# Slot pools for the normalised token tiles and the streaming token tiles in a fused scan and mixture-of-experts kernel

A Trainium2 kernel in Tile, reviewed for correctness before it was run.

## The reference

~~~python
import numpy as np
import jax
import jax.numpy as jnp
def _softmax(x, axis=-1):
    return jax.nn.softmax(x, axis=axis)
def _gelu(x):
    return jax.nn.gelu(x, approximate=True)
def _silu(x):
    return jax.nn.silu(x)
def _sigmoid(x):
    return jax.nn.sigmoid(x)
def _layernorm(x, axis=-1, eps=1e-05):
    m = jnp.mean(x, axis=axis, keepdims=True)
    v = jnp.var(x, axis=axis, keepdims=True)
    return (x - m) / jnp.sqrt(v + eps)
def _scatter_add(tgt, idx, src, axis=0):
    return tgt.at[idx].add(src)
def _segment_sum(src, seg, n):
    return jax.ops.segment_sum(src, seg, n)
kernel_name = 'mk_prb_d1_jaxref_r4_7eaeff'
def setup_inputs(seed: int=0):
    np.random.seed(seed)
    _w = jnp.asarray
    def _L0_attn_setup():
        import jax, jax.numpy as jnp
        import numpy as np
        EPS = 1e-12
        def _l2norm(t, axis=-1):
            return t / jnp.maximum(jnp.linalg.norm(t, axis=axis, keepdims=True), EPS)
        def _selective_scan(u, delta, A, Bm, Cm, D):
            uT = u.transpose(2, 0, 1)
            dT = delta.transpose(2, 0, 1)
            BT = Bm.transpose(2, 0, 1)
            CT = Cm.transpose(2, 0, 1)
            h0 = jnp.zeros(u.shape[:2] + (A.shape[1],), u.dtype)
            def step(h, inp):
                u_t, d_t, b_t, c_t = inp
                dA = jnp.exp(d_t[..., None] * A)
                h = dA * h + (d_t * u_t)[..., None] * b_t[:, None, :]
                y = jnp.einsum('bdn,bn->bd', h, c_t)
                return (h, y)
            _, ys = jax.lax.scan(step, h0, (uT, dT, BT, CT))
            y = ys.transpose(1, 2, 0)
            return y + D[None, :, None] * u
        key = jax.random.key(seed)
        ks = jax.random.split(key, 8)
        B, N, d_inner, d_state, dt_rank, K = (8, 512, 256, 16, 32, 8)
        x = jax.random.normal(ks[0], (B, N, d_inner), jnp.float32)
        means = jax.random.normal(ks[1], (K, d_inner), jnp.float32)
        prompt_weight = jax.random.normal(ks[2], (d_state, d_inner), jnp.float32) * d_inner ** (-0.5)
        x_proj_weight = jax.random.normal(ks[3], (dt_rank + 2 * d_state, d_inner), jnp.float32) * d_inner ** (-0.5)
        dt_init_std = dt_rank ** (-0.5)
        dt_projs_weight = jax.random.uniform(ks[4], (d_inner, dt_rank), jnp.float32, -dt_init_std, dt_init_std)
        dt = jnp.exp(jax.random.uniform(ks[5], (d_inner,), jnp.float32) * (np.log(0.1) - np.log(0.001)) + np.log(0.001))
        dt = jnp.clip(dt, 0.0001, None)
        dt_projs_bias = dt + jnp.log(-jnp.expm1(-dt))
        A_logs = jnp.log(jnp.broadcast_to(jnp.arange(1, d_state + 1, dtype=jnp.float32), (d_inner, d_state)))
        Ds = jnp.ones((d_inner,), jnp.float32)
        return {'x': x, 'means': means, 'prompt_weight': prompt_weight, 'x_proj_weight': x_proj_weight, 'dt_projs_weight': dt_projs_weight, 'dt_projs_bias': dt_projs_bias, 'A_logs': A_logs, 'Ds': Ds}
    _L0_attn_in = _L0_attn_setup()
    def _L0_ffn_setup():
        import jax, jax.numpy as jnp
        import numpy as np
        B, S, D = (4, 512, 256)
        E, H, TOP_K = (8, 512, 2)
        key = jax.random.key(seed)
        k_x, k_g, k_w1, k_w2, k_w3 = jax.random.split(key, 5)
        s_d = 1.0 / np.sqrt(D)
        s_h = 1.0 / np.sqrt(H)
        return {'x': jax.random.normal(k_x, (B, S, D), dtype=jnp.float32), 'w_gate': jax.random.normal(k_g, (D, E), dtype=jnp.float32) * s_d, 'w1': jax.random.normal(k_w1, (E, D, H), dtype=jnp.float32) * s_d, 'w3': jax.random.normal(k_w3, (E, D, H), dtype=jnp.float32) * s_d, 'w2': jax.random.normal(k_w2, (E, H, D), dtype=jnp.float32) * s_h}
    _L0_ffn_in = _L0_ffn_setup()
    _d = {'L0_attn_x': _L0_attn_in['x'], 'L0_attn_means': _L0_attn_in['means'], 'L0_attn_prompt_weight': _L0_attn_in['prompt_weight'], 'L0_attn_x_proj_weight': _L0_attn_in['x_proj_weight'], 'L0_attn_dt_projs_weight': _L0_attn_in['dt_projs_weight'], 'L0_attn_dt_projs_bias': _L0_attn_in['dt_projs_bias'], 'L0_attn_A_logs': _L0_attn_in['A_logs'], 'L0_attn_Ds': _L0_attn_in['Ds'], 'L0_ffn_w_gate': _L0_ffn_in['w_gate'], 'L0_ffn_w1': _L0_ffn_in['w1'], 'L0_ffn_w3': _L0_ffn_in['w3'], 'L0_ffn_w2': _L0_ffn_in['w2']}
    _x0 = _d['L0_attn_x']
    _d['L0_attn_x'] = jax.random.normal(jax.random.fold_in(jax.random.key(seed), 1), (2, 2048, 256), dtype=_x0.dtype)
    del _x0
    return _d
def reference(L0_attn_x, L0_attn_means, L0_attn_prompt_weight, L0_attn_x_proj_weight, L0_attn_dt_projs_weight, L0_attn_dt_projs_bias, L0_attn_A_logs, L0_attn_Ds, L0_ffn_w_gate, L0_ffn_w1, L0_ffn_w3, L0_ffn_w2):
    def _L0_attn_ref(x, means, prompt_weight, x_proj_weight, dt_projs_weight, dt_projs_bias, A_logs, Ds):
        import jax, jax.numpy as jnp
        import numpy as np
        EPS = 1e-12
        def _l2norm(t, axis=-1):
            return t / jnp.maximum(jnp.linalg.norm(t, axis=axis, keepdims=True), EPS)
        def _selective_scan(u, delta, A, Bm, Cm, D):
            uT = u.transpose(2, 0, 1)
            dT = delta.transpose(2, 0, 1)
            BT = Bm.transpose(2, 0, 1)
            CT = Cm.transpose(2, 0, 1)
            h0 = jnp.zeros(u.shape[:2] + (A.shape[1],), u.dtype)
            def step(h, inp):
                u_t, d_t, b_t, c_t = inp
                dA = jnp.exp(d_t[..., None] * A)
                h = dA * h + (d_t * u_t)[..., None] * b_t[:, None, :]
                y = jnp.einsum('bdn,bn->bd', h, c_t)
                return (h, y)
            _, ys = jax.lax.scan(step, h0, (uT, dT, BT, CT))
            y = ys.transpose(1, 2, 0)
            return y + D[None, :, None] * u
        dt_rank = dt_projs_weight.shape[1]
        d_state = A_logs.shape[1]
        scores = jnp.einsum('bnd,kd->bnk', _l2norm(x), _l2norm(means))
        buckets = jnp.argmax(jax.lax.stop_gradient(scores), axis=-1)
        sort_idx = jnp.argsort(buckets, axis=-1, stable=True)
        inv_idx = jnp.argsort(sort_idx, axis=-1)
        xs = jnp.take_along_axis(x, sort_idx[..., None], axis=1)
        b_sorted = jnp.take_along_axis(buckets, sort_idx, axis=1)
        cluster_prompts = means @ prompt_weight.T
        prompt = cluster_prompts[b_sorted]
        u = xs.transpose(0, 2, 1)
        x_dbl = jnp.einsum('bdl,cd->bcl', u, x_proj_weight)
        dts = x_dbl[:, :dt_rank]
        Bm = x_dbl[:, dt_rank:dt_rank + d_state]
        Cm = x_dbl[:, dt_rank + d_state:] + prompt.transpose(0, 2, 1)
        delta = jax.nn.softplus(jnp.einsum('brl,dr->bdl', dts, dt_projs_weight) + dt_projs_bias[None, :, None])
        A = -jnp.exp(A_logs)
        y = _selective_scan(u, delta, A, Bm, Cm, Ds)
        y = y.transpose(0, 2, 1)
        out = jnp.take_along_axis(y, inv_idx[..., None], axis=1)
        return out
    def _L0_ffn_ref(x, w_gate, w1, w3, w2):
        import jax, jax.numpy as jnp
        import numpy as np
        B, S, D = (4, 512, 256)
        E, H, TOP_K = (8, 512, 2)
        bsz, seq_len, embed_dim = x.shape
        xt = x.reshape(-1, embed_dim)
        T = xt.shape[0]
        logits = xt @ w_gate
        top_logits, sel = jax.lax.top_k(logits, TOP_K)
        probs = jax.nn.softmax(top_logits, axis=-1).astype(x.dtype)
        h = jax.nn.silu(jnp.einsum('td,edh->eth', xt, w1)) * jnp.einsum('td,edh->eth', xt, w3)
        y = jnp.einsum('eth,ehd->etd', h, w2)
        t_idx = jnp.arange(T)
        yk = y[sel.T, t_idx[None, :], :]
        out = jnp.einsum('ktd,tk->td', yk, probs)
        return out.reshape(bsz, seq_len, embed_dim)
    x = L0_attn_x
    xn = _layernorm(x, axis=-1)
    x = x + _L0_attn_ref(xn, L0_attn_means, L0_attn_prompt_weight, L0_attn_x_proj_weight, L0_attn_dt_projs_weight, L0_attn_dt_projs_bias, L0_attn_A_logs, L0_attn_Ds) + _L0_ffn_ref(xn, L0_ffn_w_gate, L0_ffn_w1, L0_ffn_w3, L0_ffn_w2)
    return x
_drawn_inputs = setup_inputs
def setup_inputs(seed=0):
    import zlib
    import numpy as np
    out = dict(_drawn_inputs(seed))
    spreads = {'L0_attn_Ds': (1.0, 0.2)}
    factors = {}
    for name, (base, spread) in spreads.items():
        noise = np.random.default_rng([zlib.crc32(name.encode()), seed]).standard_normal(out[name].shape)
        drawn = base * np.exp(spread * noise) if base else spread * noise
        out[name] = jnp.asarray(drawn.astype(out[name].dtype))
    for name, factor in factors.items():
        out[name] = (out[name] * factor).astype(out[name].dtype)
    return out
~~~

## The kernel before

This version deadlocked:

~~~text
DeadlockException: Deadlock detected!
Tile xn_580 (needed by I-581, InstTensorScalarPtr from kernel.py::203) is waiting for a slot of tag 'tok' of pool 'tok' (bufs=6); all of that tag's slots are held by xn_249, xn_274, xn_299, xn_324, xn_530, xn_555.
If the tiles on a line above must be live at the same time, raise bufs= for their tag or give some of them another tag.
  line 571, in kernel: with tile.TileContext(nc) as tc:
~~~

~~~python
from contextlib import ExitStack
import concourse.bass as bass
import concourse.tile as tile
from concourse import mybir
from concourse._compat import with_exitstack
from concourse.ap import dram_disjoint_views
from concourse.masks import make_identity, make_upper_triangular
F32 = mybir.dt.float32
I32 = mybir.dt.int32
AF = mybir.ActivationFunctionType
ALU = mybir.AluOpType
AX = mybir.AxisListType
PSUM = bass.MemoryType.PSUM
DRAM = bass.MemoryType.DRAM
P = 128
CH = 512
LN_EPS = 1e-5
NORM_EPS_SQ = 1e-24
LOWEST = -3.0e38
LOG1P = (
    1.0, -0.4999989, 0.33329666, -0.24951167, 0.19661018,
    -0.15263274, 0.105329506, -0.056269526, 0.019487686, -0.0031639994,
)
@with_exitstack
def scan_moe_kernel(
    ctx: ExitStack,
    tc: tile.TileContext,
    x: bass.AP,
    means: bass.AP,
    prompt_wT: bass.AP,
    x_proj_wT: bass.AP,
    dt_wT: bass.AP,
    dt_bias: bass.AP,
    a_logs: bass.AP,
    ds_: bass.AP,
    w_gate: bass.AP,
    w_all: bass.AP,
    out: bass.AP,
):
    nc = tc.nc
    B, L, D = x.shape
    K = means.shape[0]
    NS = prompt_wT.shape[1]
    R = dt_wT.shape[0]
    E = w_gate.shape[1]
    H = w_all.shape[2] // (3 * D // P)
    J = L // P
    ND = D // P
    NH = H // P
    NCH = L // CH
    JC = CH // P
    XP = R + 2 * NS
    TS = 256
    TI = TS // P
    NT = (2 * B * L - E) // TS + E
    BJ = B * J
    assert K == E == 8 and R == 32 and L % CH == 0 and H == CH
    cst = ctx.enter_context(tc.tile_pool(name="cst", bufs=1))
    tok = ctx.enter_context(tc.tile_pool(name="tok", bufs=6))
    sml = ctx.enter_context(tc.tile_pool(name="sml", bufs=1))
    prep = ctx.enter_context(tc.tile_pool(name="prep", bufs=2))
    scn = ctx.enter_context(tc.tile_pool(name="scn", bufs=2))
    wts = ctx.enter_context(tc.tile_pool(name="wts", bufs=2))
    ffn = ctx.enter_context(tc.tile_pool(name="ffn", bufs=2))
    ps_h = ctx.enter_context(tc.tile_pool(name="ps_h", bufs=2, space=PSUM))
    ps_y = ctx.enter_context(tc.tile_pool(name="ps_y", bufs=2, space=PSUM))
    ps_m = ctx.enter_context(tc.tile_pool(name="ps_m", bufs=2, space=PSUM))
    dram = ctx.enter_context(tc.tile_pool(name="dram", bufs=1, space=DRAM))
    acc = [cst.tile([P, J, D], F32, name=f"acc{b}") for b in range(B)]
    xnT = cst.tile([P, ND, L], F32, name="xnT")
    lg_all = cst.tile([P, BJ, E], F32, name="lg_all")
    prob = [cst.tile([P, BJ], F32, name=f"prob{k}") for k in range(2)]
    slot = [cst.tile([P, BJ], I32, name=f"slot{k}") for k in range(2)]
    tile_e = cst.tile([P, NT], I32, name="tile_e")
    pos = [cst.tile([P, J], I32, name=f"pos{b}") for b in range(B)]
    first = [cst.tile([K, 1], F32, name=f"first{b}") for b in range(B)]
    last = [cst.tile([K, 1], F32, name=f"last{b}") for b in range(B)]
    xs_d = [nc.dram_tensor(f"xs{b}", [L, D], F32, kind="Internal").ap() for b in range(B)]
    xg_d = nc.dram_tensor("xg", [NT * TS, D], F32, kind="Internal").ap()
    yg_d = dram.tile([NT * TS, D], F32, name="yg")
    ys_d = [dram.tile([L, D], F32, name=f"ys{b}") for b in range(B)]
    bc_d = [
        [dram.tile([2 * NS, CH], F32, name=f"bc{b}_{c}") for c in range(NCH)] for b in range(B)
    ]
    def load_x(b: int):
        rows = x[b].rearrange("(p j) d -> p j d", j=J)
        for j0 in range(0, J, JC):
            nc.sync.dma_start(acc[b][:, j0 : j0 + JC, :], rows[:, j0 : j0 + JC, :])
    load_x(0)
    ident = cst.tile([P, P], F32, name="ident")
    make_identity(nc, ident)
    before = cst.tile([P, P], F32, name="before")
    make_upper_triangular(nc, before, val=1.0, diag=False)
    ones = cst.tile([P, P], F32, name="ones")
    nc.vector.memset(ones, 1.0)
    idx_l = cst.tile([P, BJ, K], F32, name="idx_l")
    nc.gpsimd.iota(
        idx_l, pattern=[[0, BJ], [1, K]], base=-K, channel_multiplier=0,
        allow_small_or_imprecise_dtypes=True,
    )
    idx_m = cst.tile([P, K, J], F32, name="idx_m")
    nc.gpsimd.iota(
        idx_m, pattern=[[1, K], [0, J]], base=-K, channel_multiplier=0,
        allow_small_or_imprecise_dtypes=True,
    )
    keep = cst.tile([P, K, J], F32, name="keep")
    nc.vector.memset(keep, 1.0)
    nc.vector.memset(keep[:, :, 0:1], 0.0)
    keep2 = cst.tile([P, E, BJ], F32, name="keep2")
    nc.vector.memset(keep2, 1.0)
    nc.vector.memset(keep2[:, :, 0:1], 0.0)
    idx_t = cst.tile([P, NT], F32, name="idx_t")
    nc.gpsimd.iota(
        idx_t, pattern=[[1, NT]], base=0, channel_multiplier=0,
        allow_small_or_imprecise_dtypes=True,
    )
    zrow = cst.tile([P, D], F32, name="zrow")
    nc.vector.memset(zrow, 0.0)
    mrow = scn.tile([K, D], F32, tag="da", name="mrow")
    nc.sync.dma_start(mrow, means)
    rhs16 = cst.tile([P, ND, K + E], F32, name="rhs16")
    nc.sync.dma_start(rhs16[:, :, K:], w_gate.rearrange("(h p) e -> p h e", p=P))
    pwT = cst.tile([P, ND, NS], F32, name="pwT")
    nc.sync.dma_start(pwT, prompt_wT.rearrange("(h p) s -> p h s", p=P))
    xpT = cst.tile([P, ND, XP], F32, name="xpT")
    nc.sync.dma_start(xpT, x_proj_wT.rearrange("(h p) c -> p h c", p=P))
    dtT = cst.tile([R, D], F32, name="dtT")
    nc.sync.dma_start(dtT, dt_wT)
    bias = cst.tile([P, ND], F32, name="bias")
    nc.sync.dma_start(bias, dt_bias)
    dcol = cst.tile([P, ND], F32, name="dcol")
    nc.sync.dma_start(dcol, ds_)
    na = cst.tile([P, ND, NS], F32, name="na")
    nc.sync.dma_start(na, a_logs)
    load_x(1)
    slots = xg_d.rearrange("(p r) d -> p r d", p=P)
    nc.scalar.dma_start(slots, zrow.unsqueeze(1).to_broadcast([P, NT * TS // P, D]))
    def rsqrt(r, v, shape):
        s = sml.tile(shape, F32, tag="rs_s", name="rs_s")
        nc.scalar.activation(s, v, AF.Sqrt)
        nc.vector.reciprocal(r, s)
        t = sml.tile(shape, F32, tag="rs_t", name="rs_t")
        nc.vector.tensor_mul(t, v, r)
        nc.vector.tensor_mul(t, t, r)
        nc.vector.tensor_scalar(t, t, -0.5, 1.5, ALU.mult, ALU.add)
        nc.vector.tensor_mul(r, r, t)
    msq = cst.tile([K, 1], F32, name="msq")
    mjunk = scn.tile([K, D], F32, tag="hs", name="mjunk")
    nc.scalar.activation(mjunk, mrow, AF.Square, accum_out=msq)
    nc.vector.tensor_scalar_max(msq, msq, NORM_EPS_SQ)
    mr = cst.tile([K, 1], F32, name="mr")
    rsqrt(mr, msq, [K, 1])
    mn = scn.tile([K, D], F32, tag="bu", name="mn")
    nc.vector.tensor_scalar(mn, mrow, mr, None, ALU.mult)
    mT = cst.tile([P, ND, K], F32, name="mT")
    for h in range(ND):
        pt = ps_m.tile([P, 2, K], F32, tag="m", name="pt_m")
        nc.tensor.transpose(pt[:, 0, :], mn[:, h * P : (h + 1) * P], ident[:K, :K])
        nc.tensor.transpose(pt[:, 1, :], mrow[:, h * P : (h + 1) * P], ident[:K, :K])
        nc.vector.tensor_copy(rhs16[:, h, 0:K], pt[:, 0, :])
        nc.vector.tensor_copy(mT[:, h, :], pt[:, 1, :])
    cp = cst.tile([K, XP], F32, name="cp")
    nc.vector.memset(cp, 0.0)
    pc = ps_m.tile([K, NS], F32, tag="m", name="pc")
    for h in range(ND):
        nc.tensor.matmul(pc, lhsT=mT[:, h, :], rhs=pwT[:, h, :], start=h == 0, stop=h == ND - 1)
    nc.vector.tensor_copy(cp[:, R + NS :], pc)
    def over(v, last_dim):
        return v.unsqueeze(2).to_broadcast([P, v.shape[1], last_dim])
    def first_of_max(v, tag):
        n = v.shape[1]
        m = sml.tile([P, n], F32, tag=f"m{tag}", name="fm_m")
        nc.vector.tensor_reduce(m, v, AX.X, ALU.max)
        c = sml.tile([P, n, K], F32, tag="fm_c", name="fm_c")
        nc.vector.tensor_tensor(c, v, over(m, K), ALU.is_equal)
        nc.vector.tensor_mul(c, c, idx_l[:, 0:n, :])
        i = sml.tile([P, n], F32, tag=f"i{tag}", name="fm_i")
        nc.vector.tensor_reduce(i, c, AX.X, ALU.min)
        return m, i
    def prepare_tokens(b: int):
        nm = sml.tile([P, J], F32, tag="nm", name="nm")
        ve = sml.tile([P, J], F32, tag="ve", name="ve")
        for j0 in range(0, J, JC):
            nj = nm[:, j0 : j0 + JC]
            nc.vector.tensor_reduce(nj, acc[b][:, j0 : j0 + JC, :], AX.X, ALU.add)
            nc.vector.tensor_scalar_mul(nj, nj, -1.0 / D)
            for j in range(j0, j0 + JC):
                junk = scn.tile([P, D], F32, tag="hs", name="junk")
                nc.scalar.activation(
                    junk, acc[b][:, j, :], AF.Square, bias=nm[:, j : j + 1],
                    accum_out=ve[:, j : j + 1],
                )
        nc.vector.tensor_scalar(ve, ve, 1.0 / D, LN_EPS, ALU.mult, ALU.add)
        rstd = sml.tile([P, J], F32, tag="rstd", name="rstd")
        rsqrt(rstd, ve, [P, J])
        ssq = sml.tile([P, J], F32, tag="ssq", name="ssq")
        xns = []
        for j0 in range(0, J, JC):
            xn = tok.tile([P, JC, D], F32, tag="tok", name="xn")
            xns.append(xn)
            for i in range(JC):
                j = j0 + i
                nc.vector.tensor_scalar(
                    xn[:, i, :], acc[b][:, j, :], nm[:, j : j + 1], rstd[:, j : j + 1],
                    ALU.add, ALU.mult,
                )
                junk = scn.tile([P, D], F32, tag="hs", name="junk")
                nc.scalar.activation(junk, xn[:, i, :], AF.Square, accum_out=ssq[:, j : j + 1])
            for h in range(ND):
                pt = ps_m.tile([P, JC, P], F32, tag="m", name="pt_x")
                for i in range(JC):
                    nc.tensor.transpose(pt[:, i, :], xn[:, i, h * P : (h + 1) * P], ident)
                to = xnT[:, h, j0 * P : (j0 + JC) * P]
                if h:
                    nc.scalar.copy(to, pt.rearrange("p i t -> p (i t)"))
                else:
                    nc.vector.tensor_copy(to, pt.rearrange("p i t -> p (i t)"))
        psc = ps_m.tile([P, J, K + E], F32, tag="m", name="psc")
        for j in range(J):
            for h in range(ND):
                nc.tensor.matmul(
                    psc[:, j, :], lhsT=xnT[:, h, j * P : (j + 1) * P], rhs=rhs16[:, h, :],
                    start=h == 0, stop=h == ND - 1,
                )
        sc = sml.tile([P, J, K], F32, tag="sc", name="sc")
        nc.vector.tensor_scalar_max(ssq, ssq, NORM_EPS_SQ)
        rn = sml.tile([P, J], F32, tag="rn", name="rn")
        rsqrt(rn, ssq, [P, J])
        nc.vector.tensor_tensor(sc, psc[:, :, 0:K], over(rn, K), ALU.mult)
        nc.vector.tensor_copy(lg_all[:, b * J : (b + 1) * J, :], psc[:, :, K:])
        _, bk = first_of_max(sc, "b")
        oh = sml.tile([P, K, J], F32, tag="oh", name="oh")
        nc.vector.tensor_tensor(
            oh, idx_m, bk.unsqueeze(1).to_broadcast([P, K, J]), ALU.is_equal
        )
        cum = sml.tile([P, K, J], F32, tag="cum", name="cum")
        nc.vector.tensor_tensor_scan(
            cum.rearrange("p k j -> p (k j)"), keep.rearrange("p k j -> p (k j)"),
            oh.rearrange("p k j -> p (k j)"), 0.0, ALU.mult, ALU.add,
        )
        tot = sml.tile([P, K], F32, tag="tot", name="tot")
        nc.vector.tensor_copy(tot, cum[:, :, J - 1])
        pn = ps_m.tile([P, 2 * K + 2], F32, tag="m", name="pn")
        nc.tensor.matmul(pn[:, 0:K], lhsT=before, rhs=tot, start=True, stop=True)
        nc.tensor.matmul(pn[:, K : 2 * K], lhsT=ones, rhs=tot, start=True, stop=True)
        nc.tensor.matmul(
            pn[0:K, 2 * K : 2 * K + 1], lhsT=tot, rhs=ones[:, 0:1], start=True, stop=True
        )
        cnt = sml.tile([P, K], F32, tag="cnt", name="cnt")
        nc.vector.tensor_copy(cnt, pn[:, K : 2 * K])
        base = sml.tile([P, K], F32, tag="base", name="base")
        nc.vector.tensor_tensor_scan(base, ones[:, 0:K], cnt, 0.0, ALU.mult, ALU.add)
        nc.vector.tensor_sub(base, base, cnt)
        nc.vector.scalar_tensor_tensor(base, base, -1.0, pn[:, 0:K], ALU.add, ALU.add)
        cntT = sml.tile([K, 1], F32, tag="cntT", name="cntT")
        nc.vector.tensor_copy(cntT, pn[0:K, 2 * K : 2 * K + 1])
        po = ps_m.tile([K, 1], F32, tag="m", name="po")
        nc.tensor.matmul(po, lhsT=before[0:K, 0:K], rhs=cntT, start=True, stop=True)
        nc.vector.tensor_copy(first[b], po)
        nc.vector.tensor_add(last[b], first[b], cntT)
        nc.vector.tensor_tensor(cum, cum, over(base, J), ALU.add)
        nc.vector.tensor_mul(cum, cum, oh)
        posf = sml.tile([P, J], F32, tag="posf", name="posf")
        nc.vector.tensor_reduce(posf, cum.rearrange("p k j -> p j k"), AX.X, ALU.add)
        nc.vector.tensor_copy(pos[b], posf)
        for j, view in enumerate(dram_disjoint_views(xs_d[b], J)):
            nc.gpsimd.indirect_dma_start(
                out=view, out_offset=bass.IndirectOffsetOnAxis(ap=pos[b][:, j : j + 1], axis=0),
                in_=xns[j // JC][:, j % JC, :], in_offset=None,
            )
        return xns
    def route(xns):
        lg = lg_all
        m1, i1 = first_of_max(lg, "1")
        oh1 = sml.tile([P, BJ, E], F32, tag="oh1", name="oh1")
        nc.vector.tensor_tensor(oh1, idx_l, over(i1, E), ALU.is_equal)
        nc.vector.scalar_tensor_tensor(lg, oh1, LOWEST, lg, ALU.mult, ALU.add)
        m2, i2 = first_of_max(lg, "2")
        oh2 = sml.tile([P, BJ, E], F32, tag="oh2", name="oh2")
        nc.vector.tensor_tensor(oh2, idx_l, over(i2, E), ALU.is_equal)
        both = sml.tile([P, E, BJ], F32, tag="both", name="both")
        nc.vector.tensor_add(both.rearrange("p e j -> p j e"), oh1, oh2)
        cum = sml.tile([P, E, BJ], F32, tag="cum2", name="cum2")
        nc.vector.tensor_tensor_scan(
            cum.rearrange("p e j -> p (e j)"), keep2.rearrange("p e j -> p (e j)"),
            both.rearrange("p e j -> p (e j)"), 0.0, ALU.mult, ALU.add,
        )
        tot = sml.tile([P, E], F32, tag="tot2", name="tot2")
        nc.vector.tensor_copy(tot, cum[:, :, BJ - 1])
        pn = ps_m.tile([P, 2 * E], F32, tag="m", name="pn2")
        nc.tensor.matmul(pn[:, 0:E], lhsT=before, rhs=tot, start=True, stop=True)
        nc.tensor.matmul(pn[:, E:], lhsT=ones, rhs=tot, start=True, stop=True)
        n_i = sml.tile([P, E], I32, tag="n_i", name="n_i")
        nc.vector.tensor_scalar(n_i, pn[:, E:], float(TS - 1), None, ALU.add)
        nc.vector.tensor_scalar(
            n_i, n_i, TS.bit_length() - 1, None, ALU.logical_shift_right
        )
        nt = sml.tile([P, E], F32, tag="nt", name="nt")
        nc.vector.tensor_copy(nt, n_i)
        end = sml.tile([P, E], F32, tag="end", name="end")
        nc.vector.tensor_tensor_scan(end, ones[:, 0:E], nt, 0.0, ALU.mult, ALU.add)
        base = sml.tile([P, E], F32, tag="base2", name="base2")
        nc.vector.tensor_sub(base, end, nt)
        nc.vector.tensor_scalar(base, base, float(TS), -1.0, ALU.mult, ALU.add)
        nc.vector.tensor_add(base, base, pn[:, 0:E])
        nc.vector.tensor_tensor(cum, cum, over(base, BJ), ALU.add)
        for oh, s in ((oh1, slot[0]), (oh2, slot[1])):
            at = sml.tile([P, BJ, E], F32, tag="at", name="at_slot")
            nc.vector.tensor_mul(at, oh, cum.rearrange("p e j -> p j e"))
            sf = sml.tile([P, BJ], F32, tag="sf", name="sf")
            nc.vector.tensor_reduce(sf, at, AX.X, ALU.add)
            nc.vector.tensor_copy(s, sf)
        views = dram_disjoint_views(xg_d, 2 * BJ)
        for b in range(B):
            for j in range(J):
                for k in range(2):
                    n = b * J + j
                    nc.gpsimd.indirect_dma_start(
                        out=views[2 * n + k],
                        out_offset=bass.IndirectOffsetOnAxis(ap=slot[k][:, n : n + 1], axis=0),
                        in_=xns[b][j // JC][:, j % JC, :], in_offset=None,
                    )
        ge = sml.tile([P, NT, E], F32, tag="ge", name="ge")
        nc.vector.tensor_tensor(
            ge, over(idx_t, E), end.unsqueeze(1).to_broadcast([P, NT, E]), ALU.is_ge
        )
        te = sml.tile([P, NT], F32, tag="te", name="te")
        nc.vector.tensor_reduce(te, ge, AX.X, ALU.add)
        nc.vector.tensor_scalar_min(te, te, float(E - 1))
        nc.vector.tensor_copy(tile_e, te)
        nc.vector.tensor_sub(m2, m2, m1)
        nc.scalar.activation(prob[1], m2, AF.Exp)
        nc.vector.tensor_scalar_add(prob[0], prob[1], 1.0)
        nc.vector.reciprocal(prob[0], prob[0])
        nc.vector.tensor_mul(prob[1], prob[1], prob[0])
    xns = [prepare_tokens(b) for b in range(B)]
    route(xns)
    nc.scalar.activation(na, na, AF.Exp)
    nc.vector.tensor_scalar_mul(na, na, -1.0)
    def prepare_scan(b: int, c: int):
        xs = tok.tile([P, JC, D], F32, tag="tok", name="xs")
        nc.sync.dma_start(
            xs, xs_d[b][c * CH : (c + 1) * CH, :].rearrange("(i p) d -> p i d", p=P)
        )
        u = prep.tile([P, ND, CH], F32, tag="u", name="u")
        for h in range(ND):
            pt = ps_m.tile([P, JC, P], F32, tag="m", name="pt_u")
            for i in range(JC):
                nc.tensor.transpose(pt[:, i, :], xs[:, i, h * P : (h + 1) * P], ident)
            nc.scalar.copy(u[:, h, :], pt.rearrange("p i t -> p (i t)"))
        at = prep.tile([K, CH], F32, tag="e", name="at", bufs=1)
        nc.gpsimd.iota(
            at, pattern=[[1, CH]], base=c * CH, channel_multiplier=0,
            allow_small_or_imprecise_dtypes=True,
        )
        member = prep.tile([K, CH], F32, tag="r", name="member", bufs=1)
        nc.vector.tensor_scalar(member, at, first[b], None, ALU.is_ge)
        nc.vector.scalar_tensor_tensor(member, at, last[b], member, ALU.is_lt, ALU.mult)
        px = ps_m.tile([XP, CH], F32, tag="m", name="px")
        for h in range(ND):
            nc.tensor.matmul(px, lhsT=xpT[:, h, :], rhs=u[:, h, :], start=h == 0, stop=False)
        nc.tensor.matmul(px, lhsT=cp, rhs=member, start=False, stop=True)
        xd = prep.tile([XP, CH], F32, tag="xd", name="xd")
        nc.scalar.copy(xd, px)
        nc.sync.dma_start(bc_d[b][c], xd[R:XP, :])
        dl = prep.tile([P, ND, CH], F32, tag="dl", name="dl")
        for h in range(ND):
            pd = ps_m.tile([P, CH], F32, tag="m", name="pd")
            nc.tensor.matmul(
                pd, lhsT=dtT[:, h * P : (h + 1) * P], rhs=xd[0:R, :], start=True, stop=True
            )
            e = prep.tile([P, CH], F32, tag="e", name="e", bufs=1)
            nc.scalar.activation(e, pd, AF.Abs, bias=bias[:, h : h + 1])
            nc.scalar.activation(e, e, AF.Exp, scale=-1.0)
            r = prep.tile([P, CH], F32, tag="r", name="r", bufs=1)
            nc.scalar.activation(r, pd, AF.Relu, bias=bias[:, h : h + 1])
            d = dl[:, h, :]
            nc.vector.tensor_scalar(d, e, LOG1P[-1], None, ALU.mult)
            for k in LOG1P[-2::-1]:
                nc.vector.scalar_tensor_tensor(d, d, k, e, ALU.add, ALU.mult)
            nc.vector.tensor_add(d, d, r)
        du = prep.tile([P, ND, CH], F32, tag="du", name="du")
        nc.vector.tensor_mul(du, dl, u)
        for h in range(ND):
            nc.scalar.activation(u[:, h, :], u[:, h, :], AF.Copy, scale=dcol[:, h : h + 1])
        return u, dl, du
    carry = cst.tile([P, NS, ND], F32, name="carry")
    def scan_state(b: int, c: int, n: int, y, dl, du):
        bc = scn.tile([P, 2, CH], F32, tag="bc", name="bc", bufs=3)
        nc.sync.dma_start(
            bc, bc_d[b][c].rearrange("(t n) l -> n t l", t=2)[n].partition_broadcast(P)
        )
        for h in range(ND):
            da = scn.tile([P, CH], F32, tag="da", name="da")
            nc.scalar.activation(da, dl[:, h, :], AF.Exp, scale=na[:, h, n : n + 1])
            bu = scn.tile([P, CH], F32, tag="bu", name="bu")
            nc.vector.tensor_mul(bu, du[:, h, :], bc[:, 0, :])
            hs = scn.tile([P, CH], F32, tag="hs", name="hs")
            start = carry[:, n, h : h + 1] if c else 0.0
            nc.vector.tensor_tensor_scan(hs, da, bu, start, ALU.mult, ALU.add)
            if c < NCH - 1:
                nc.scalar.copy(carry[:, n, h : h + 1], hs[:, CH - 1 : CH])
            hc = scn.tile([P, CH], F32, tag="hc", name="hc")
            nc.gpsimd.tensor_mul(hc, hs, bc[:, 1, :])
            nc.gpsimd.tensor_add(y[:, h, :], y[:, h, :], hc)
    def finish_scan(b: int, c: int, y):
        yt = tok.tile([P, JC, D], F32, tag="tok", name="yt")
        for i0 in range(0, JC, 2):
            pt = ps_m.tile([P, 2, D], F32, tag="m", name="pt_y")
            for i in range(2):
                for h in range(ND):
                    nc.tensor.transpose(
                        pt[:, i, h * P : (h + 1) * P],
                        y[:, h, (i0 + i) * P : (i0 + i + 1) * P], ident,
                    )
            nc.scalar.copy(yt[:, i0 : i0 + 2, :], pt)
        nc.sync.dma_start(
            ys_d[b][c * CH : (c + 1) * CH, :].rearrange("(i p) d -> p i d", p=P), yt
        )
    out_rows = [out[b].rearrange("(p j) d -> p j d", j=J) for b in range(B)]
    def add_scan(b: int, j0: int):
        yg = tok.tile([P, JC, D], F32, tag="tok", name="yg")
        for i in range(JC):
            nc.gpsimd.indirect_dma_start(
                out=yg[:, i, :], out_offset=None, in_=ys_d[b],
                in_offset=bass.IndirectOffsetOnAxis(ap=pos[b][:, j0 + i : j0 + i + 1], axis=0),
            )
        to = acc[b][:, j0 : j0 + JC, :]
        nc.gpsimd.tensor_add(to, to, yg)
    def load_tile(t: int):
        e = nc.sync.value_load(tile_e[0:1, t : t + 1], min_val=0, max_val=E - 1)
        w = wts.tile([P, 3 * ND * H], F32, tag="w", name="w_sb")
        nc.sync.dma_start(w, w_all[bass.ds(e, 1), :, :].rearrange("e p c -> p (e c)"))
        xg = ffn.tile([P, TI, D], F32, tag="xg", name="xg_sb")
        nc.sync.dma_start(
            xg, xg_d[t * TS : (t + 1) * TS, :].rearrange("(i p) d -> p i d", p=P)
        )
        return w, xg
    def tile_up(w, xg):
        pt = ps_m.tile([P, ND, TI, P], F32, tag="m", name="pt_g")
        for h in range(ND):
            for i in range(TI):
                nc.tensor.transpose(pt[:, h, i, :], xg[:, i, h * P : (h + 1) * P], ident)
        xT = ffn.tile([P, ND, TS], F32, tag="xT", name="xT")
        nc.scalar.copy(xT, pt.rearrange("p h i t -> p h (i t)"))
        w1, w3 = (
            w[:, k * ND * H : (k + 1) * ND * H].rearrange("p (h f) -> p h f", h=ND)
            for k in range(2)
        )
        g = ffn.tile([P, NH, TS], F32, tag="g", name="g")
        for f0 in range(0, NH, 2):
            p1 = ps_h.tile([P, 2, TS], F32, tag="h1", name="p1_ps")
            p3 = ps_h.tile([P, 2, TS], F32, tag="h3", name="p3_ps")
            for wk, p in ((w1, p1), (w3, p3)):
                for f in range(2):
                    for h in range(ND):
                        nc.tensor.matmul(
                            p[:, f, :], lhsT=wk[:, h, (f0 + f) * P : (f0 + f + 1) * P],
                            rhs=xT[:, h, :], start=h == 0, stop=h == ND - 1,
                        )
            t = ffn.tile([P, 2, TS], F32, tag="t", name="t_sb")
            nc.scalar.activation(t, p1, AF.Tanh, scale=0.5)
            nc.vector.scalar_tensor_tensor(t, t, 1.0, p1, ALU.add, ALU.mult)
            nc.vector.scalar_tensor_tensor(g[:, f0 : f0 + 2, :], t, 0.5, p3, ALU.mult, ALU.mult)
        return g
    def tile_down(t: int, w, g):
        w2 = w[:, 2 * ND * H :].rearrange("p (f d) -> p f d", f=NH)
        py = ps_y.tile([P, TI, D], F32, tag="y", name="py")
        for i in range(TI):
            for f in range(NH):
                nc.tensor.matmul(
                    py[:, i, :], lhsT=g[:, f, i * P : (i + 1) * P], rhs=w2[:, f, :],
                    start=f == 0, stop=f == NH - 1,
                )
        yo = ffn.tile([P, TI, D], F32, tag="yo", name="yo")
        nc.scalar.copy(yo, py)
        nc.sync.dma_start(
            yg_d[t * TS : (t + 1) * TS, :].rearrange("(i p) d -> p i d", p=P), yo
        )
    def add_experts(b: int, j0: int):
        for k in range(2):
            yg = tok.tile([P, JC, D], F32, tag="tok", name="ye")
            for i in range(JC):
                n = b * J + j0 + i
                nc.gpsimd.indirect_dma_start(
                    out=yg[:, i, :], out_offset=None, in_=yg_d,
                    in_offset=bass.IndirectOffsetOnAxis(ap=slot[k][:, n : n + 1], axis=0),
                )
                to = acc[b][:, j0 + i, :]
                nc.vector.scalar_tensor_tensor(
                    to, yg[:, i, :], prob[k][:, n : n + 1], to, ALU.mult, ALU.add
                )
    def store(b: int, j0: int):
        nc.sync.dma_start(out_rows[b][:, j0 : j0 + JC, :], acc[b][:, j0 : j0 + JC, :])
    blocks = [(b, j0) for b in range(B) for j0 in range(0, J, JC)]
    loaded = [load_tile(0), load_tile(1)]
    pending = []
    def unit(t: int):
        if t < NT:
            g = tile_up(*loaded[t])
        if pending:
            p, gp = pending.pop()
            tile_down(p, loaded[p][0], gp)
            if p + 2 < NT:
                loaded.append(load_tile(p + 2))
        if t < NT:
            pending.append((t, g))
    pieces = [(b, c) for b in range(B) for c in range(NCH)]
    last_slot, step, done, added = len(pieces) * NS * 3 // 4, 0, 0, 0
    ready = prepare_scan(*pieces[0])
    for k, (b, c) in enumerate(pieces):
        y, dl, du = ready
        for n in range(NS):
            scan_state(b, c, n, y, dl, du)
            step += 1
            while done <= NT and done * last_slot < step * (NT + 1):
                unit(done)
                done += 1
            if done > NT and n % 4 == 3 and added < len(blocks):
                add_experts(*blocks[added])
                added += 1
            if n == NS // 2 and k + 1 < len(pieces):
                ready = prepare_scan(*pieces[k + 1])
        finish_scan(b, c, y)
        if c == NCH - 1:
            for j0 in range(0, J, JC):
                add_scan(b, j0)
                if b == B - 1:
                    store(b, j0)
        if (b, c) == (B - 1, NCH - 2):
            while added < len(blocks):
                add_experts(*blocks[added])
                added += 1
            for bb, j0 in blocks:
                if bb < B - 1:
                    store(bb, j0)
def kernel(
    L0_attn_x, L0_attn_means, L0_attn_prompt_weight, L0_attn_x_proj_weight,
    L0_attn_dt_projs_weight, L0_attn_dt_projs_bias, L0_attn_A_logs, L0_attn_Ds,
    L0_ffn_w_gate, L0_ffn_w1, L0_ffn_w3, L0_ffn_w2,
):
    import numpy as np
    import concourse.bacc as bacc
    from concourse.bass_utils import run_bass_kernel_spmd
    def columns(v):
        v = np.asarray(v)
        return v.reshape(-1, P, *v.shape[1:]).swapaxes(0, 1)
    def rows(w):
        w = np.asarray(w)
        return w.reshape(w.shape[0], -1, P, w.shape[2]).swapaxes(1, 2).reshape(w.shape[0], P, -1)
    ins = {
        "x": L0_attn_x,
        "means": L0_attn_means,
        "prompt_wT": np.asarray(L0_attn_prompt_weight).T,
        "x_proj_wT": np.asarray(L0_attn_x_proj_weight).T,
        "dt_wT": np.asarray(L0_attn_dt_projs_weight).T,
        "dt_bias": columns(L0_attn_dt_projs_bias),
        "a_logs": columns(L0_attn_A_logs),
        "ds": columns(L0_attn_Ds),
        "w_gate": L0_ffn_w_gate,
        "w_all": np.concatenate([rows(L0_ffn_w1), rows(L0_ffn_w3), rows(L0_ffn_w2)], axis=2),
    }
    ins = {f"in_{k}_dram": np.ascontiguousarray(v) for k, v in ins.items()}
    nc = bacc.Bacc("TRN2", target_bir_lowering=False, num_devices=1)
    args = [
        nc.dram_tensor(k, v.shape, mybir.dt.from_np(v.dtype), kind="ExternalInput").ap()
        for k, v in ins.items()
    ]
    shape = ins["in_x_dram"].shape
    args.append(nc.dram_tensor("out_0_dram", shape, F32, kind="ExternalOutput").ap())
    with tile.TileContext(nc) as tc:
        scan_moe_kernel(tc, *args)
    r = run_bass_kernel_spmd(nc, [ins], core_ids=[0])
    return r.results[0]["out_0_dram"]
~~~

## The change

The normalised token blocks `xn` are needed from `prepare_tokens` until `route` has scattered them to the expert slots, so all blocks of both batches are live together. The change gives them their own tag `xn` with one slot per block (`bufs=BJ // JC`). The tag `tok`, now at four slots, is left to the short-lived tiles `xs`, `yt`, `yg` and `ye`. The dataflow and arithmetic stay as they were.

~~~diff
--- before.py
+++ after.py
@@ -55,9 +55,9 @@
     NT = (2 * B * L - E) // TS + E
     BJ = B * J
     assert K == E == 8 and R == 32 and L % CH == 0 and H == CH
     cst = ctx.enter_context(tc.tile_pool(name="cst", bufs=1))
-    tok = ctx.enter_context(tc.tile_pool(name="tok", bufs=6))
+    tok = ctx.enter_context(tc.tile_pool(name="tok", bufs=4))
     sml = ctx.enter_context(tc.tile_pool(name="sml", bufs=1))
     prep = ctx.enter_context(tc.tile_pool(name="prep", bufs=2))
     scn = ctx.enter_context(tc.tile_pool(name="scn", bufs=2))
     wts = ctx.enter_context(tc.tile_pool(name="wts", bufs=2))
@@ -195,9 +195,9 @@
         rsqrt(rstd, ve, [P, J])
         ssq = sml.tile([P, J], F32, tag="ssq", name="ssq")
         xns = []
         for j0 in range(0, J, JC):
-            xn = tok.tile([P, JC, D], F32, tag="tok", name="xn")
+            xn = tok.tile([P, JC, D], F32, tag="xn", name="xn", bufs=BJ // JC)
             xns.append(xn)
             for i in range(JC):
                 j = j0 + i
                 nc.vector.tensor_scalar(
~~~

## The check

The check is the build for the chip, then a run in the instruction-level simulator with its race detector on. The run must end, and the outputs must be finite and agree with the reference within bounds. The ways it can end:

A. it passes
B. a data race: two accesses to the same memory (SBUF, PSUM or DRAM) that nothing orders, a PSUM bank conflict among them
C. a semaphore race: a wait that different increments can meet, or an increment or clear that is not ordered with a wait and can change what the wait sees
D. deadlock or hang: instructions wait on each other for ever, whether the build finds the cycle, the simulator stops, or the run times out
E. NaN or inf turns up in an output or on the way
F. wrong values: finite, but they differ from the reference by more than the check allows
G. a read of memory that was never written or still holds another tile's data, or an access out of bounds
H. the build refuses the kernel: no space, an operand or instruction that the hardware rules do not allow, or a check of the builder such as low-precision accumulation
I. the chip stops the program with an error

## The review, before the run

**Sizes.** B=2, L=2048, D=256, J=16, JC=4, BJ=32, ND=2, NH=4, CH=512, NT=(8192-8)//256+8=39.

**The old deadlock.** `route` reads `in_=xns[b][j // JC][:, j % JC, :]` for both batches. Eight `xn` tiles must therefore be held at once, and the old tag had six slots. `BJ // JC` is 8, so every `xn` now has its own slot and that wait is gone.

**The remaining `tok` users.**
- `xs` is freed after its transposes, `yt` after its store, and `yg` and `ye` after their adds.
- Each release depends only on work earlier in program order, so four slots suffice.
- `prep` with two slots covers `ready` plus the current piece.
- In code order, `w` and `xg_sb` are refilled by `load_tile(p + 2)` only after `tile_down(p)`.
- No new wait cycle was found.

**SBUF space.** All pools are entered on one `ctx`, so all are open together and their slots add up. Bytes per partition:
- `cst`: `acc` 2×16384, `xnT` 16384, and about 10240 of small tiles (`ident`, `before`, `ones`, `idx_l`, `keep2`, `zrow`, `dtT`, `lg_all` and others). This is about 59392.
- `tok` pool: a `[P, JC, D]` F32 tile is 4096. Tag `tok` takes 4×4096=16384 and tag `xn` takes 8×4096=32768, giving 49152. Before the change it was 6×4096=24576.
- `sml`: `oh1`, `oh2`, `both`, `cum2`, `at` and `fm_c` at 1024 each, `ge` 1248, `sc`, `oh` and `cum` at 512 each, and small ones. This is about 10656.
- `prep`: `u`, `dl` and `du` 8192 each, `xd` 4096, `e` and `r` 2048 each, giving 32768.
- `scn`: `da`, `hs`, `bu` and `hc` 4096 each, `bc` 3×4096, giving 28672.
- `wts`: 2×12288=24576.
- `ffn`: `xg`, `xT`, `t` and `yo` 4096 each, `g` 8192, giving 24576.

The sum is about 229792 bytes, or 224.4 KiB. The Trainium skill's page "SBUF — State Buffer" gives 224 KiB active per partition on trn2, of which about 208 KiB (212992) is usable after the DMA descriptor scratch. The old version summed to about 205216, leaving roughly 7.6 KiB. The change adds a net 6 slots × 4096 = 24576 bytes, so the total passes the usable limit by about 16.4 KiB.

Padding cannot explain this away. The large tiles alone, meaning `acc`, `xnT`, `tok`, `prep`, `scn`, `wts` and `ffn`, come to 208896 bytes. The small constants and `sml` add about 20 KiB. Slots belong to a tag of an open pool, so `xn` slots are not lent to `prep` or `ffn` after `route`.

**PSUM.** `ps_h` has two tags × 2 banks, `ps_y` 2 and `ps_m` 2, which is exactly 8 banks. Every tile is at most 2 KiB. The groups in `psc`, `p1` and `py` that share a bank are issued one after another, so a later `start` clears no open sum.

**Races.** The Tile tiles are tracked. `xs_d` and `xg_d` are plain DRAM tensors written through `dram_disjoint_views`. Neither their use nor the zero fill of `slots` is changed. They hold the main ordering doubt if the build succeeds.

**Unwritten data.** `xg_d` is zero filled before the scatter, so padding rows are defined. Every `yg_d` row is stored by `tile_down`. `carry` is read only when `c` is nonzero.

**Numerics.** The LOG1P polynomial, the refined `rsqrt` and the tanh form of SiLU are unchanged and finite. Argmax and top-2 near-ties are the only sensitive choice.

**Least trusted place.** `xn = tok.tile([P, JC, D], F32, tag="xn", name="xn", bufs=BJ // JC)`: its 32 KiB is only partly repaid by the two `tok` slots given up.

Chances: A 5%, B 2%, C 0.5%, D 2%, E 0.5%, F 1%, G 1%, H 87.5%, I 0.5%.

Forecast: H

## The result

The version was refused by the build.

~~~text
ValueError: Not enough space for pool "ffn" with 24 kb per partition, max_allocated=0 in MemoryType.SB. There was 7.4375 kb per partition left
  Pool allocated at kernel.py:64
  line 572, in kernel: scan_moe_kernel(tc, *args)
~~~

## The repair

A later version passed the same check. Against the failing version:

~~~diff
--- before.py
+++ after.py
@@ -56,7 +56,7 @@
     BJ = B * J
     assert K == E == 8 and R == 32 and L % CH == 0 and H == CH
     cst = ctx.enter_context(tc.tile_pool(name="cst", bufs=1))
-    tok = ctx.enter_context(tc.tile_pool(name="tok", bufs=4))
+    tok = ctx.enter_context(tc.tile_pool(name="tok", bufs=9))
     sml = ctx.enter_context(tc.tile_pool(name="sml", bufs=1))
     prep = ctx.enter_context(tc.tile_pool(name="prep", bufs=2))
     scn = ctx.enter_context(tc.tile_pool(name="scn", bufs=2))
@@ -67,7 +67,6 @@
     ps_m = ctx.enter_context(tc.tile_pool(name="ps_m", bufs=2, space=PSUM))
     dram = ctx.enter_context(tc.tile_pool(name="dram", bufs=1, space=DRAM))
     acc = [cst.tile([P, J, D], F32, name=f"acc{b}") for b in range(B)]
-    xnT = cst.tile([P, ND, L], F32, name="xnT")
     lg_all = cst.tile([P, BJ, E], F32, name="lg_all")
     prob = [cst.tile([P, BJ], F32, name=f"prob{k}") for k in range(2)]
     slot = [cst.tile([P, BJ], I32, name=f"slot{k}") for k in range(2)]
@@ -195,8 +194,9 @@
         rsqrt(rstd, ve, [P, J])
         ssq = sml.tile([P, J], F32, tag="ssq", name="ssq")
         xns = []
+        psc = ps_y.tile([P, J, K + E], F32, tag="y", name="psc")
         for j0 in range(0, J, JC):
-            xn = tok.tile([P, JC, D], F32, tag="xn", name="xn", bufs=BJ // JC)
+            xn = tok.tile([P, JC, D], F32, tag="tok", name="xn")
             xns.append(xn)
             for i in range(JC):
                 j = j0 + i
@@ -206,22 +206,22 @@
                 )
                 junk = scn.tile([P, D], F32, tag="hs", name="junk")
                 nc.scalar.activation(junk, xn[:, i, :], AF.Square, accum_out=ssq[:, j : j + 1])
+            xnT = tok.tile([P, ND, CH], F32, tag="xnT", name="xnT", bufs=2)
             for h in range(ND):
                 pt = ps_m.tile([P, JC, P], F32, tag="m", name="pt_x")
                 for i in range(JC):
                     nc.tensor.transpose(pt[:, i, :], xn[:, i, h * P : (h + 1) * P], ident)
-                to = xnT[:, h, j0 * P : (j0 + JC) * P]
+                to = xnT[:, h, :]
                 if h:
                     nc.scalar.copy(to, pt.rearrange("p i t -> p (i t)"))
                 else:
                     nc.vector.tensor_copy(to, pt.rearrange("p i t -> p (i t)"))
-        psc = ps_m.tile([P, J, K + E], F32, tag="m", name="psc")
-        for j in range(J):
-            for h in range(ND):
-                nc.tensor.matmul(
-                    psc[:, j, :], lhsT=xnT[:, h, j * P : (j + 1) * P], rhs=rhs16[:, h, :],
-                    start=h == 0, stop=h == ND - 1,
-                )
+            for i in range(JC):
+                for h in range(ND):
+                    nc.tensor.matmul(
+                        psc[:, j0 + i, :], lhsT=xnT[:, h, i * P : (i + 1) * P],
+                        rhs=rhs16[:, h, :], start=h == 0, stop=h == ND - 1,
+                    )
         sc = sml.tile([P, J, K], F32, tag="sc", name="sc")
         nc.vector.tensor_scalar_max(ssq, ssq, NORM_EPS_SQ)
         rn = sml.tile([P, J], F32, tag="rn", name="rn")
~~~

## Which parts matter

Each of these was run through the same check:

- only the part of the repair at lines 59 to 59 (from `tok = ctx.enter_context(tc.tile_pool(name="tok", bufs=4))`) of the failing version: was refused by the build ("ValueError: Not enough space for pool "wts" with 24 kb per partition, max_allocated=0 in MemoryType.SB. There was 11.4375 kb per partition left /   Pool allocated at kernel.py:63 /   line 572, in kernel: scan_moe_kernel(tc, *args)")
- only the part of the repair at lines 198 to 199 (from `for j0 in range(0, J, JC):`) of the failing version: deadlocked ("DeadlockException: Deadlock detected! / Tile xn_532 (needed by I-533, InstTensorScalarPtr from kernel.py::204) is waiting for a slot of tag 'tok' of pool 'tok' (bufs=4); all of that tag's slots are held by xn_250, xn_275, xn_300, xn_325. / If the tiles on a line above must be live at the same time, raise bufs= for their tag or give some of them another tag.")
- only the part of the repair at lines 209 to 209 (from `for h in range(ND):`) of the failing version: was refused by the build ("IndexError: slice (Some(512), Some(1024), None) for dimension 2 is out of range [0, 512] for [128, 2, 512] /   line 573, in kernel: scan_moe_kernel(tc, *args) /   line 337, in scan_moe_kernel: xns = [prepare_tokens(b) for b in range(B)]")
- only the part of the repair at lines 213 to 213 (from `to = xnT[:, h, j0 * P : (j0 + JC) * P]`) of the failing version: was refused by the build ("AssertionError: tensor_copy free size mismatch: AP[0] has 2048 elements per partition, AP[1] has 512 elements per partition /   line 572, in kernel: scan_moe_kernel(tc, *args) /   line 336, in scan_moe_kernel: xns = [prepare_tokens(b) for b in range(B)]")
- the repair without its part at lines 59 to 59 (from `tok = ctx.enter_context(tc.tile_pool(name="tok", bufs=4))`) of the failing version: deadlocked ("DeadlockException: Deadlock detected! / Tile xn_534 (needed by I-535, InstTensorScalarPtr from kernel.py::203) is waiting for a slot of tag 'tok' of pool 'tok' (bufs=4); all of that tag's slots are held by xn_249, xn_283, xn_317, xn_351. / If the tiles on a line above must be live at the same time, raise bufs= for their tag or give some of them another tag.")
- the repair without its part at lines 213 to 213 (from `to = xnT[:, h, j0 * P : (j0 + JC) * P]`) of the failing version: was refused by the build ("IndexError: slice (Some(512), Some(1024), None) for dimension 2 is out of range [0, 512] for [128, 2, 512] /   line 572, in kernel: scan_moe_kernel(tc, *args) /   line 336, in scan_moe_kernel: xns = [prepare_tokens(b) for b in range(B)]")

## Why

The pools are opened on one `ctx`, so their slots must all fit in a partition together. A `[P, JC, D]` F32 tile takes 4 × 256 × 4 bytes = 4 KiB. Before the change, the `tok` pool held six slots, or 24 KiB.

Two lines changed that. `tok = ctx.enter_context(tc.tile_pool(name="tok", bufs=4))` keeps 16 KiB for tag `tok`. `xn = tok.tile([P, JC, D], F32, tag="xn", name="xn", bufs=BJ // JC)` adds 32 // 4 = 8 slots, or 32 KiB. Without `offset=`, a slot of one tag does not serve another, so the pool grew to 48 KiB.

`ffn` is opened last of the SBUF pools. Its tags `xg`, `xT`, `t` and `yo` take 4 KiB each and `g` takes 8 KiB, which is the 24 kb of the message. Only 7.4375 kb was left, so the kernel is 16.5625 KiB too large. The growth of 24 KiB came out of the 31.4375 KiB that `ffn` would otherwise have found. By the same sums, the earlier version had 7.4375 KiB spare, and it did get as far as the scheduler.

The repair acts in two places:

- **Token slots.** `xn` returns to tag `tok`, now `bufs=9`. The eight `xn` tiles and the streaming tiles share nine slots, 36 KiB in place of 48, which saves 12 KiB.
- **The transposed tokens.** The resident `xnT = cst.tile([P, ND, L], F32, name="xnT")`, 16 KiB, is removed. `xnT = tok.tile([P, ND, CH], F32, tag="xnT", name="xnT", bufs=2)` takes 8 KiB, which saves 8 KiB.

Together they free 20 KiB against the 16.5625 needed, leaving about 3.4 KiB. By arithmetic neither is enough alone: nine shared slots with the whole `xnT` would still be 4.5625 KiB short, and the small `xnT` with twelve slots 8.5625 KiB short (both not run). Even eight shared slots with the whole `xnT` would be 0.5625 KiB short (not run).

The small `xnT` is possible because its only reader is the score matmul. The repair moves that matmul into the `j0` loop, with `xnT[:, h, i * P : (i + 1) * P]`.

The runs of parts agree:

- **Only line 59.** With `bufs=9` and the separate `xn` tag, the pool is 68 KiB. Space runs out one pool earlier, at `wts`, with 11.4375 kb left: 7.4375 + 24 − 20.
- **Only lines 198 to 199.** The space complaint is gone, but the old deadlock returns with four slots.
- **The repair without line 59.** It deadlocks too. Each `prepare_tokens` call makes J // JC = 4 `xn` tiles. The four holders, `xn_249`, `xn_283`, `xn_317` and `xn_351`, come first in code order, and the waiter `xn_534` is the fifth, from batch 1. The holders are read again in `route`, by scatters whose `slot` offsets are computed from `lg_all` of both batches and so depend on the waiter, so the waiter cannot get a slot.
- **Lines 209 and 213.** Run alone, or with line 213 left out, they fail on shapes. They are pieces of one edit to `xnT` and say nothing about space.

So the repair cures the shortage and keeps all eight `xn` tiles live. Moving `psc` from `ps_m` to `ps_y` concerns PSUM and frees no SBUF; no run isolates it. Whether eight slots instead of nine would do with the small `xnT` is not run. Nor was the wait behaviour of the failing version's four-slot `tok` tag ever reached, because the build stopped first.

## On a chip

No program is produced, so nothing wrong runs on a chip, but the space in a partition is physically limited. The Trainium skill's page "SBUF — State Buffer" gives 224 KiB active per partition and about 208 KiB usable after the descriptor scratch. If the builder's limit is that 208 KiB, as the review's tally plus the reported remainder suggests, the demand was about 224.56 KiB, beyond even the active memory.

## The review in hindsight

The review forecast H and named the cause. The deciding step was to add up every open pool instead of judging only the tag that had deadlocked: "The change adds a net 6 slots × 4096 = 24576 bytes, so the total passes the usable limit by about 16.4 KiB." The tool's figures give 24 − 7.4375 = 16.5625 KiB, so the tally was within about 0.16 KiB.

Its estimate that the old version left "roughly 7.6 KiB" is also close to the 7.4375 kb that the tool reports, since the pool's growth equals the size of `ffn`.

It also said that slots belong to a tag of an open pool and are not lent onward after `route`. That closed the way by which the 32 KiB might have seemed free.

Its claim that four `tok` slots suffice for the streaming tiles was never tested, because the build stopped first.

## What to carry to other kernels

When a slot deadlock is cured by a new tag or a larger `bufs=`, add up the bytes of all pools open at the same time before accepting it; the pool that the tool names may be an innocent one opened later. Without `offset=`, a separate tag adds its slots to the pool, while tiles that share a tag share its slots, so compare both layouts in bytes. If the live tiles cannot be fewer, look for a resident buffer whose only reader can be moved next to its writer, as `xnT` was here.
